# A change to a kernel

A Trainium2 kernel in raw Bass. Each change is traced through the code before it is run; then its result is given, and at the end why.

## The inputs

The reference program's inputs, by name, type and shape:

~~~text
L0_attn_X: float32 [2, 2048, 512]
L0_attn_ln_g: float32 [512]
L0_attn_ln_b: float32 [512]
L0_attn_Wq: float32 [512, 512]
L0_attn_bq: float32 [512]
L0_attn_Wk: float32 [512, 512]
L0_attn_bk: float32 [512]
L0_attn_Wv: float32 [512, 512]
L0_attn_bv: float32 [512]
L0_attn_Wo: float32 [512, 512]
L0_attn_bo: float32 [512]
L0_ffn_gate_up_packed: int32 [2816, 64]
L0_ffn_gate_up_scales: float16 [4, 2816]
L0_ffn_down_packed: int32 [512, 176]
L0_ffn_down_scales: float16 [11, 512]
~~~

## The kernel

This version passes the check below. Parts that the changes do not touch are left out, as marked.

~~~python
import concourse.bass as bass
import concourse.mybir as mybir
F32 = mybir.dt.float32
F16 = mybir.dt.float16
BF16 = mybir.dt.bfloat16
I32 = mybir.dt.int32
U16 = mybir.dt.uint16
ALU = mybir.AluOpType
ACT = mybir.ActivationFunctionType
AX = mybir.AxisListType
B, S, D, H, DH = 2, 2048, 512, 16, 32
T = B * S
I = 1408
IC = I // 128
KC = D // 128
# ... lines 16 to 29 left out
XR0 = XB0 + 8192
# ... lines 31 to 34 left out
class Signal:
    def __init__(self, nc, name, step=1):
        self.sem, self.step, self.n, self.turn = nc.alloc_semaphore(name), step, 0, {}
    def up(self, key=None):
        self.n += self.step
        if key is not None:
            self.turn[key] = self.n
        return self.sem, self.step
    def at(self, key):
        return self.sem, self.turn.get(key, 0)
    def now(self):
        return self.sem, self.n
    def mark(self, key):
        self.turn[key] = self.n
# ... lines 49 to 52 left out
        if key not in self.place:
# ... lines 54 to 62 left out
    def wait_ge(self, sem, value):
        if self.e is not None:
            assert value > 0, sem.name
            if self.seen.get(sem.name, 0) < value:
                self.seen[sem.name] = value
                self.e.wait_ge(sem, value)
    def then_inc(self, sem, value):
        return self
    def matmul(self, *a, **k):
        return self.e.matmul(*a, **k) if self.e else self
    def transpose(self, *a, **k):
        return self.e.transpose(*a, **k) if self.e else self
    def activation(self, *a, **k):
        return self.e.activation(*a, **k) if self.e else self
    def tensor_tensor(self, *a, **k):
        return self.e.tensor_tensor(*a, **k) if self.e else self
    def tensor_scalar(self, *a, **k):
        return self.e.tensor_scalar(*a, **k) if self.e else self
# ... lines 81 to 98 left out
    def dma_start(self, *a, **k):
        return self.e.dma_start(*a, **k) if self.e else self
class Prog:
    def __init__(self, nc, a):
# ... lines 103 to 105 left out
        self.dg = nc.dram_tensor("dg", [IC, 128, 1024], F16).ap()
        self.dd = nc.dram_tensor("dd", [IC, 128, 2 * D], F16).ap()
        self.dk = nc.dram_tensor("dk", [32, 4 * S], F16).ap()
        bank = [nc.alloc_psum_tensor(f"ps{i}", [128, 512], F32) for i in range(2)]
        pair = [nc.alloc_psum_tensor(f"pp{i}", [128, 2, 512], F32) for i in range(3)]
        self.b = [bank[0][:, :], bank[1][:, :]] + [pair[i][:, n, :] for i in range(3) for n in range(2)]
# ... lines 112 to 115 left out
        self.set_signals = self.sign("const_set")
        self.V = self.sign("dve_step")
# ... lines 118 to 121 left out
    def at(self, shape, dt, off):
        self.nuid += 1
        return self.nc.alloc_sbuf_tensor_at(f"sb{self.nuid}", list(shape), dt, offset=BASE + off)
    def sign(self, name, step=1):
        s = Signal(self.nc, name, step)
        self.signals.append(s)
        return s
    def constants(self):
# ... lines 130 to 135 left out
        self.idf = take([128, 128], F32, 512)
        self.idh = take([128, 128], F16, 256)
        self.idb = take([128, 128], BF16, 256)
# ... lines 139 to 142 left out
        self.mv = take([128, 4, 2], F32, 32)
        self.rr = take([128, 8], F32, 32)
        self.rs, self.r4 = self.rr[:, 0:4], self.rr[:, 4:8]
# ... lines 146 to 156 left out
    def ffn_memory(self):
        self.wg = self.at([128, IC, KC, 2, 128], F16, WG0)
        self.wd = self.at([128, IC, 2, D], F16, WD0)
        self.x1 = [self.at([128, KC, 512], F16, X0 + 8192 * i) for i in range(2)]
        self.x2 = [self.at([128, KC, 512], F16, X0 + 8192 * i + 4096) for i in range(2)]
# ... lines 162 to 164 left out
        self.h1 = [self.at([128, 512], F16, H0 + 2048 * i) for i in range(3)]
        self.h2 = [self.at([128, 512], F16, H0 + 6144 + 2048 * i) for i in range(3)]
        self.sil = [self.at([128, 512], F32, H0 + 12288 + 2048 * i) for i in range(2)]
        self.h = [self.at([128, 512], F32, H0 + 16384 + 2048 * i) for i in range(2)]
        self.xb = [self.at([128, 512], F32, XB0 + 2048 * i) for i in range(4)]
        self.xr = [self.at([128, 512], F32, XR0 + 2048 * i) for i in range(4)]
        self.marks = self.at([32, 4, 512], F16, H0)
        self.rows = self.at([16, 128], F32, XR0 + 7168)
        o = X0 + 16384
# ... lines 174 to 179 stand in the diff
        self.qs = self.at([128, 4, 2, S], F16, QS0)
        self.ks = self.at([128, 4, 2, S], F16, C0)
        self.v = self.at([128, 16, D], F32, C0 + 32768)
        o = QS0 + 32768
        self.kp = [self.at([128, 4, S], F16, KP0), self.at([128, 4, S], F16, o)]
        self.qp = [self.at([128, 4, S], F16, o + 65536 - 49152 * i) for i in range(2)]
        self.avn = self.qs[:, :, :, :].rearrange("p g a s -> p g (a s)").bitcast(F32)
def rsqrt_dve(e, p, out, x, scale, eps, mult, w, done=None, key=None):
# ... lines 188 to 190 left out
    e.tensor_scalar(v, x, scale / mult ** 2, eps / mult ** 2, ALU.mult, ALU.add).then_inc(*V.up())
# ... lines 192 to 196 left out
    e.tensor_scalar(g.bitcast(I32), t.bitcast(I32), -1.0, float(0x5F3759DF), ALU.mult, ALU.add).then_inc(*V.up())
    yield
    for n in range(3):
        e.wait_ge(*V.now())
        e.tensor_tensor(t, g, g, ALU.mult).then_inc(*V.up())
        yield
        e.wait_ge(*V.now())
        e.scalar_tensor_tensor(t, t, -0.5, v, ALU.mult, ALU.mult).then_inc(*V.up())
        yield
        e.wait_ge(*V.now())
        e.scalar_tensor_tensor(out if n == 2 else g, t, 1.5, g, ALU.add, ALU.mult).then_inc(
            *(done.up(key) if done and n == 2 else V.up()))
        yield
def norm_dve(e, p, ready, done, key, scale=1.0, eps=1e-5):
    V = p.V
    st, mv, rs, w = p.st, p.mv, p.rs, p.w4
    for tb in range(4):
        e.wait_ge(*ready)
        e.bn_stats(st[:, tb, :], p.xb[tb][:, :]).then_inc(*V.up())
        yield
        e.wait_ge(*V.now())
        e.bn_aggr(mv[:, tb, :], st[:, tb, :]).then_inc(*V.up())
        yield
    yield from rsqrt_dve(e, p, rs[:, :], mv[:, :, 1], scale, eps, 1.0, w)
    e.wait_ge(*V.now())
    for tb in range(4):
        x = p.xb[tb][:, :]
        e.tensor_scalar(x, x, mv[:, tb, 0:1], rs[:, tb:tb + 1], ALU.subtract, ALU.mult).then_inc(*done.up((*key, tb)))
        yield
class Ffn:
    def __init__(self, p, ph):
        self.p, self.ph, self.deq = p, ph, ph == 0
# ... lines 229 to 233 left out
        n = f"f{ph}_"
        self.x_in, self.res_in, self.stored = (p.sign(n + x, 16) for x in ("x_in", "res_in", "stored"))
        self.normed, self.turned = p.sign(n + "normed"), p.sign(n + "turned")
        self.x1_made, self.x2_made = p.sign(n + "x1_made"), p.sign(n + "x2_made")
        self.gu_done, self.ev_act, self.ev_dve = (p.sign(n + x) for x in ("gu_done", "ev_act", "ev_dve"))
        self.added, self.silu_done, self.h_made = (p.sign(n + x) for x in ("added", "silu_done", "h_made"))
        self.h1_made, self.h2_made, self.down_done = (p.sign(n + x) for x in ("h1_made", "h2_made", "down_done"))
        self.y_copied, self.squared, self.x_out = (p.sign(n + x) for x in ("y_copied", "squared", "x_out"))
        self.rms_root, self.isd_root = p.sign(n + "rms_root"), p.sign(n + "isd_root")
        self.rooted = p.sign(n + "rooted")
        self.isd_made, self.rms_made, self.y_scaled = (p.sign(n + x) for x in ("isd_made", "rms_made", "y_scaled"))
        self.last_h, self.last_h2 = p.sign(n + "last_h"), p.sign(n + "last_h2")
        self.final_out = p.sign(n + "final_out")
        self.ring, self.Y = Ring(p.b[0:4]), p.b[4:8]
        if self.deq:
            self.pk_in, self.sc_in, self.vec_in, self.mk_out, self.w_out = (
# ... lines 250 to 255 stand in the diff
        else:
            self.w_in = [p.sign(f"{n}w_in{i}", 16) for i in range(IC)]
        self.plan = list(self.order())
    def order(self):
        deq, ph = self.deq, self.ph
        if deq:
# ... lines 262 to 278 stand in the diff
            for i in range(IC):
                n = tt * IC + i
                for c in range(KC):
                    for u in (1, 0):
# ... lines 283 to 288 stand in the diff
                        yield "h2", n - 1
                    d = 4 * n + c - LAG
                    if d >= 0:
                        yield "down", d // 4, d % 4
                    yield from slots.get((i, c), ())
                    if first and i + 1 < IC and c < 3:
                        yield "weight", 3 * (i + 1) + c
                    if first and c == 0 and i == 0:
                        yield "decode", 2, 99
                    if first and c >= 2 and i + 3 < IC:
                        yield "decode", i + 3, 4 if c < 3 else 99
                    if tt + 1 < NT:
                        if c == 1 and i >= IC - 4 and not first:
                            yield "turn", tt + 1, i - IC + 4
                        if i == IC - 1 and first:
                            yield "turn", tt + 1, c
# ... lines 305 to 313 left out
                if deq and tt in (2, 3) and i >= 3 and i - 3 + 8 * (tt - 2) < IC:
# ... lines 315 to 324 left out
    def norm_a(self, tt):
        return [("apply", tt, tb) for tb in range(4)]
# ... lines 327 to 340 left out
    def slots(self, tt):
# ... lines 342 to 352 left out
        def every(*chunks):
            return [(i, c) for i in chunks for c in range(KC)]
        if tt + 1 < NT:
            first = self.deq and tt == 0
            steps = self.norm_v(tt + 1)
            place(steps[:4], v(6, 7) if first else v(1, 2), (1, 1, 1, 1))
            if tt:
                place([("roots", tt)] * 18, every(4, 5), (3, 3, 3, 3, 3, 3, 0, 0))
            else:
                place(steps[4:], v(8, 9) if first else v(3, 4), (4, 2, 4, 3))
            place(self.norm_a(tt + 1), a(9, 9) if first else ((5, 3), (6, 1), (6, 2), (6, 3)), (2, 2) if first else (1, 1, 1, 1))
# ... lines 364 to 372 left out
        by = self.ev_act if c == 0 or (c == 1 and u == 1) else self.ev_dve
        return by.at((tt, i, c, u))
    def bank_free(self, key):
# ... lines 376 to 378 left out
        if what == "turn":
            return self.x2_made.at(tuple(at))
        i, part = divmod(at[0], 3)
        return self.w_kept.at(at[0]) if part < 2 else self.wl_kept.at(i)
    def acc_ready(self, n, c, u):
        tt, i = divmod(n, IC)
# ... lines 385 to 387 left out
def ffn_pe(e, p, f):
    ring = f.ring
    for what, *at in f.plan:
        if what == "scales":
            e.wait_ge(*p.set_signals.at("identity"))
            e.wait_ge(*f.sc_wide.at(1))
            for t in range(22):
                k = e.transpose(p.b[4][:, 4 * t:4 * t + 4], p.sc32[0:4, 128 * t:128 * t + 128], p.idf[0:4, 0:4])
            k.then_inc(*f.sc_turned.up(0))
            for t in range(4):
                k = e.transpose(p.b[5][:, 11 * t:11 * t + 11], p.sc32[0:11, 2816 + 128 * t:2944 + 128 * t],
                                p.idf[0:11, 0:11])
            k.then_inc(*f.sc_turned.up(1))
        elif what == "turn":
            tt, c = at
            bank, before = ring.take(("turn", tt, c))
            if before:
                e.wait_ge(*f.bank_free(before))
            elif f.ph == 1:
                e.wait_ge(*p.out.y_made.at((1, 8 + c)))
            for tb in range(4):
                e.wait_ge(*f.normed.at((tt, tb)))
                k = e.transpose(bank[:, 128 * tb:128 * tb + 128], p.xb[tb][:, 128 * c:128 * c + 128], p.idf[:, :])
            k.then_inc(*f.turned.up((tt, c)))
        elif what == "weight":
            i, part = divmod(at[0], 3)
            r = at[0] % 2
            bank, before = ring.take(("weight", at[0]))
# ... lines 416 to 423 stand in the diff
            e.wait_ge(*p.set_signals.at("identity"))
            e.transpose(p.b[7][:, 0:16], p.rows[:, :], p.idf[0:16, 0:16]).then_inc(*f.vec_turned.up(0))
        elif what == "group":
            tt, i, c, u = at
            bank, before = ring.take(("group", tt, i, c, u))
            if before:
                e.wait_ge(*f.bank_free(before))
            e.wait_ge(*f.x2_made.at((tt, c)))
            if f.deq:
# ... lines 433 to 435 left out
            w = p.wg[:, IC - 1 - i, c, u, :]
            e.matmul(bank, w, p.x1[tt % 2][:, c, :], start=True, stop=False)
            e.matmul(bank, w, p.x2[tt % 2][:, c, :], start=False, stop=True).then_inc(*f.gu_done.up((tt, i, c, u)))
        elif what == "down":
# ... lines 440 to 442 left out
            c = slice(128 * tb, 128 * tb + 128)
# ... lines 444 to 446 left out
            if i == 0 and tt == 0:
                e.wait_ge(*(f.vec_kept.at(0) if f.deq else p.out.y_made.at((1, 15))))
            if f.deq:
# ... lines 450 to 454 left out
            e.matmul(y, h2[:, c], p.wd[:, i, 0, :], start=False, stop=i == IC - 1).then_inc(*f.down_done.up((n, tb)))
def widen_act(e, p, f, m):
    i, part = divmod(m, 3)
    if part == 2:
        return
    o = 384 * (i % 2) + 128 * part
# ... lines 461 to 467 stand in the diff
    for what, *at in plan:
        if what == "scales":
            e.wait_ge(*f.sc_in.at("all"))
# ... lines 471 to 476 stand in the diff
            e.activation(p.sg[:, IC:2 * IC, :].rearrange("p a b -> p (a b)"), p.b[4][:, 44:88], ACT.Copy,
                         scale=1.0 / (XS * HS)).then_inc(*f.sc_kept.up(0))
            e.wait_ge(*f.sc_turned.at(1))
            e.activation(p.sd[:, :, :].rearrange("p a b -> p (a b)"), p.b[5][:, 0:44], ACT.Copy).then_inc(
                *f.sc_kept.up(1))
        elif what == "turn":
            tt, c = at
            e.wait_ge(*f.turned.at((tt, c)))
            if tt >= 2 and c == 0:
                e.wait_ge(*f.gu_done.at((tt - 2, IC - 1, KC - 1, 1)))
            e.activation(p.x1[tt % 2][:, c, :], f.ring.of(("turn", tt, c)), ACT.Copy, scale=XS).then_inc(
                *f.x1_made.up((tt, c)))
        elif what == "scaled":
            widen_act(e, p, f, at[0])
        elif what == "weight":
            i, part = divmod(at[0], 3)
# ... lines 493 to 499 stand in the diff
            if at[0] + 2 < 3 * IC:
                widen_act(e, p, f, at[0] + 2)
        elif what == "vectors":
            e.wait_ge(*f.mk_out.at("all"))
        elif what == "evac":
            tt, i, c, u = at
# ... lines 506 to 510 left out
            if f.deq:
                e.wait_ge(*f.sc_kept.at(0))
            if c == 0:
# ... lines 514 to 517 left out
                e.activation(p.acc[u][n % 3][:, :], f.ring.of(("group", *at)), ACT.Copy, scale=s).then_inc(
                    *f.ev_act.up((tt, i, c, u)))
            else:
                if n >= 2:
                    e.wait_ge(*f.added.at(n - 2))
                e.activation(p.tmp[n % 2][:, :], f.ring.of(("group", *at)), ACT.Copy, scale=s).then_inc(
# ... lines 524 to 535 left out
        elif what == "h1":
# ... lines 537 to 540 left out
            e.activation(p.h1[n % 3][:, :], p.h[n % 2][:, :], ACT.Copy).then_inc(*f.h1_made.up(n))
        elif what == "down":
            n, tb = at
            tt, i = divmod(n, IC)
            if i == IC - 1:
                e.wait_ge(*f.down_done.at((n, tb)))
                if f.final(tt):
                    e.wait_ge(*f.squared.now())
                    e.activation(p.junk[:, :], f.Y[tb], ACT.Square, accum_out=p.ss[:, tb:tb + 1]).then_inc(
                        *f.squared.up((tt, tb)))
                    continue
# ... lines 552 to 558 stand in the diff
            e.activation(x, x, ACT.Identity, scale=p.rs[:, tb:tb + 1], bias=p.w4[:, 0, tb:tb + 1]).then_inc(
                *f.normed.up((tt, tb)))
        elif what == "last" and at[0] < NT - 1:
            tt, tb = at
            y = p.ysb[tb][:, :]
            e.wait_ge(*(f.rms_root if tt < NT - 1 else f.rms_made).at(tt))
            e.activation(y, y, ACT.Copy, scale=p.r4[:, tb:tb + 1]).then_inc(*f.y_scaled.up((tt, tb)))
        elif what == "square" and not f.final(at[0]):
            tt, tb = at
            e.wait_ge(*f.y_copied.at((tt, tb)))
            if f.squared.n:
                e.wait_ge(*f.squared.now())
            e.activation(p.junk[:, :], p.ysb[tb][:, :], ACT.Square, accum_out=p.ss[:, tb:tb + 1]).then_inc(
                *f.squared.up((tt, tb)))
# ... lines 573 to 579 stand in the diff
    for m in range(4):
        sh = 9 - 4 * m
        e.tensor_scalar(p.vv[:, m, half], u, abs(sh), 0x1E00,
                        ALU.logical_shift_left if sh >= 0 else ALU.logical_shift_right,
                        ALU.bitwise_and).then_inc(*p.V.up(("bits", i, m)))
        yield
    v = p.vv[:, :, half]
    e.wait_ge(*p.V.at(("bits", i, 3)))
    e.tensor_scalar(v, v, 0x7000, None, ALU.add).then_inc(*p.V.up(("sign", i)))
    yield
    e.wait_ge(*p.V.at(("sign", i)))
    e.tensor_scalar(v, v, 0x8E00, None, ALU.bitwise_and).then_inc(*p.V.up())
    f.decoded.turn[i] = p.V.n
    yield
def ffn_dve(e, p, f, plan, gens):
    V = p.V
    for what, *at in plan:
        if what == "stat":
            tt, tb = at
            e.wait_ge(*f.x_in.at(tt))
            e.bn_stats(p.st[:, tb, :], p.xb[tb][:, :]).then_inc(*V.up())
            e.wait_ge(*V.now())
            e.bn_aggr(p.mv[:, tb, :], p.st[:, tb, :]).then_inc(*V.up(("mv", f.ph, tt)))
        elif what == "isd":
            tt = at[0]
# ... lines 605 to 610 stand in the diff
                gens["d", i] = decode_dve(e, p, f, i)
            for _ in range(k):
                next(gens["d", i], 0)
        elif what == "turn":
            tt, c = at
            e.wait_ge(*f.x1_made.at((tt, c)))
            if tt >= 2 and c == 0:
                e.wait_ge(*f.gu_done.at((tt - 2, IC - 1, KC - 1, 1)))
            e.scalar_tensor_tensor(p.x2[tt % 2][:, c, :], f.ring.of(("turn", tt, c)), XS, p.x1[tt % 2][:, c, :],
                                   ALU.mult, ALU.subtract).then_inc(*f.x2_made.up((tt, c)))
        elif what == "weight":
            i, part = divmod(at[0], 3)
            if part == 2:
                e.wait_ge(*f.w_kept.at(at[0]))
                e.tensor_tensor(p.wd[:, i, 1, :], f.ring.of(("weight", at[0])), p.wd[:, i, 0, :],
                                ALU.subtract).then_inc(*f.wl_kept.up(i))
        elif what == "vectors":
# ... lines 628 to 630 left out
            e.tensor_scalar(p.bias[:, 2, :], p.bias[:, 2, :], SC, None, ALU.mult).then_inc(*f.vec_kept.up(1))
            e.tensor_scalar(p.bias[:, 0:2, :], p.bias[:, 0:2, :], PS, None, ALU.mult).then_inc(*f.vec_kept.up(2))
        elif what == "evac":
# ... lines 634 to 639 left out
            if f.deq:
                e.wait_ge(*f.sc_kept.at(0))
            e.wait_ge(*f.acc_ready(n, c, u))
            e.scalar_tensor_tensor(a, f.ring.of(("group", *at)), p.sg[:, IC * u + i, c:c + 1], a, ALU.mult,
# ... lines 644 to 648 left out
        elif what == "silu":
            n = at[0]
            if f.deq and n < IC:
                gate_dve(e, p, f, n)
            elif n == NT * IC - 1:
# ... lines 654 to 656 left out
                e.tensor_tensor(p.h[n % 2][:, :], p.sil[n % 2][:, :], p.acc[1][n % 3][:, :], ALU.mult).then_inc(
                    *f.last_h.up(n))
        elif what == "h2" and at[0] == NT * IC - 1:
# ... lines 660 to 662 left out
            e.tensor_tensor(p.h2[n % 3][:, :], p.h[n % 2][:, :], p.h1[n % 3][:, :], ALU.subtract).then_inc(
                *f.last_h2.up(n))
        elif what == "last" and at[0] == NT - 1:
# ... lines 666 to 670 left out
            e.scalar_tensor_tensor(x, f.Y[tb] if f.ph else p.ysb[tb][:, :], p.r4[:, tb:tb + 1], x, ALU.mult, ALU.add).then_inc(
# ... lines 672 to 682 left out
def isd_dve(e, p, f, tt):
    yield from rsqrt_dve(e, p, p.rs[:, :], p.mv[:, :, 1], 1.0, 1e-5, 1.0, p.w4)
    e.wait_ge(*p.V.now())
    e.scalar_tensor_tensor(p.w4[:, 0, :], p.mv[:, :, 0], -1.0, p.rs[:, :], ALU.mult, ALU.mult).then_inc(*f.isd_made.up(tt))
    yield
def roots_pool(e, p, f, tt):
    R, ahead = f.rooted, tt + 1 == NT
    c = slice(4, 8) if ahead and f.ph else slice(0, 8)
    v, g, t = p.w8[:, 0, c], p.w8[:, 1, c], p.w8[:, 2, c]
    e.wait_ge(*f.squared.at((tt - 1, 3)))
    if f.rooted.n:
        e.wait_ge(*f.rooted.now())
    e.tensor_scalar(p.w8[:, 0, 4:8], p.ss[:, :], 4.0 / D, 4e-6, ALU.mult, ALU.add).then_inc(*R.up())
    if not (ahead and f.ph):
        scale, eps = (1.0 + 1e-5, 1e-10) if ahead else (1.0, 1e-5)
        e.wait_ge(*p.V.at(("mv", f.ph, tt + 1)))
        e.tensor_scalar(p.w8[:, 0, 0:4], p.mv[:, :, 1], scale, eps, ALU.mult, ALU.add).then_inc(*R.up())
    yield
    e.wait_ge(*R.now())
    e.tensor_scalar(g.bitcast(I32), v.bitcast(I32), -0.5, float(0x5F3759DF), ALU.mult, ALU.add).then_inc(*R.up())
    yield
    e.wait_ge(*R.now())
    e.tensor_scalar(v, v, -0.5, None, ALU.mult).then_inc(*R.up())
    e.tensor_tensor(t, g, g, ALU.mult).then_inc(*R.up())
    yield
    for n in range(3):
        e.wait_ge(*R.now())
        e.tensor_tensor(t, t, v, ALU.mult).then_inc(*R.up())
# ... lines 711 to 715 left out
        e.tensor_tensor(p.rr[:, c] if n == 2 else g, t, g, ALU.mult).then_inc(
            *(f.rms_root.up(tt - 1) if n == 2 else R.up()))
        yield
        if n < 2:
            e.wait_ge(*R.now())
            e.tensor_tensor(t, g, g, ALU.mult).then_inc(*R.up())
            yield
    if not ahead:
        e.wait_ge(*f.rms_root.at(tt - 1))
        e.tensor_scalar(t[:, 0:4], p.mv[:, :, 0], -1.0, None, ALU.mult).then_inc(*R.up())
        yield
        e.wait_ge(*R.now())
        e.tensor_tensor(p.w4[:, 0, :], t[:, 0:4], p.rs[:, :], ALU.mult).then_inc(*f.isd_root.up(tt + 1))
        yield
def ahead_dve(e, p, f):
    q = p.qkv
    for tb in range(4):
        e.wait_ge(*q.x_in.at((0, 0)))
        e.bn_stats(p.st[:, tb, :], p.xb[tb][:, :]).then_inc(*p.V.up())
        yield
        e.wait_ge(*p.V.now())
        e.bn_aggr(p.mv[:, tb, :], p.st[:, tb, :]).then_inc(*p.V.up(("mv", 0, NT)))
        yield
    e.wait_ge(*f.rms_root.at(NT - 2))
    for tb in range(4):
        x = p.xb[tb][:, :]
        e.tensor_scalar(x, x, p.mv[:, tb, 0:1], p.rs[:, tb:tb + 1], ALU.subtract, ALU.mult).then_inc(
            *q.normed.up((0, 0, tb)))
        yield
def gate_dve(e, p, f, n):
# ... lines 746 to 749 left out
    e.tensor_tensor(p.h[n % 2][:, :], p.sil[n % 2][:, :], p.acc[1][n % 3][:, :], ALU.mult).then_inc(*f.h_made.up(n))
def constants_pool(e, p):
    c = p.set_signals
    e.memset(p.idf[:, :], 0.0).then_inc(*c.up("i0"))
# ... lines 754 to 757 left out
    e.affine_select(out=p.idf[:, :], in_=p.idf[:, :], compare_op=ALU.not_equal, fill=1.0, base=0,
# ... lines 759 to 766 left out
    e.tensor_copy(p.idh[:, :], p.idf[:, :]).then_inc(*c.up())
    e.tensor_copy(p.idb[:, :], p.idf[:, :]).then_inc(*c.up("idb"))
# ... lines 769 to 773 left out
def halves(f, n):
    if f.deq and n < IC:
        return (slice(0, 256), (n, "half")), (slice(256, 512), n)
    return (slice(0, 512), n),
def ffn_pool(e, p, f, plan):
    roots = {}
    for what, *at in plan:
        if what in ("scaled", "weight"):
            todo = [at[0]] if what == "scaled" else [at[0] + 2] if at[0] + 2 < 3 * IC else []
            for m in todo:
                i, part = divmod(m, 3)
                if part < 2:
                    continue
                o = 384 * (i % 2) + 128 * part
                v = p.vv[:, :, o:o + 128].bitcast(F16).rearrange("p b (g q) -> p g q b", g=4)
                s = p.sd[:, :, i].unsqueeze(2).unsqueeze(3).broadcast_to([128, 4, 32, 4])
                e.wait_ge(p.V.sem, f.decoded.turn.get(i, 0))
# ... lines 791 to 793 left out
                w = p.w32[m % 2][:, :, :].rearrange("p g (q b) -> p g q b", b=4)
                for g, key in ((0, (m, "half")), (2, m)):
                    g = slice(g, g + 2)
                    e.tensor_tensor(w[:, g], v[:, g], s[:, g], ALU.mult).then_inc(*f.scaled.up(key))
# ... lines 798 to 809 left out
        elif what == "silu":
            n = at[0]
            if not (f.deq and n < IC) and n < NT * IC - 1:
# ... lines 813 to 818 left out
                e.tensor_tensor(p.h[n % 2][:, :], p.sil[n % 2][:, :], p.acc[1][n % 3][:, :], ALU.mult).then_inc(
# ... lines 820 to 831 left out
        elif what == "h2" and at[0] < NT * IC - 1:
# ... lines 833 to 836 left out
            for x, key in halves(f, n):
                e.tensor_tensor(p.h2[n % 3][:, x], p.h[n % 2][:, x], p.h1[n % 3][:, x], ALU.subtract).then_inc(
                    *f.h2_made.up(key))
def weight_pieces(p, i):
    return ((p.wg[:, IC - 1 - i, :, :, :].rearrange("p a b c -> p (a b c)"), p.dg[i]),
            (p.wd[:, i, :, :].rearrange("p a b -> p (a b)"), p.dd[i]))
def ffn_load_sp(e, p, f, tt):
    if tt >= 1:
        e.wait_ge(*f.turned.at((tt - 1, KC - 1)))
    if f.ph == 1:
        e.wait_ge(*p.out.stored[tt % 4].at((tt // 4, 3)))
    for tb in range(4):
        e.dma_start(p.xb[tb][:, :], f.src[tt, tb]).then_inc(*f.x_in.up(tt))
# ... lines 850 to 863 stand in the diff
    e.dma_start(p.bvb[:, :], a["L0_attn_bv"].partition_broadcast(128)).then_inc(*f.vec_in.up())
    e.dma_start(p.bob[:, :], a["L0_attn_bo"].partition_broadcast(128)).then_inc(*f.vec_in.up("all"))
    e.wait_ge(*p.set_signals.at("marks"))
    for r in range(4):
        e.dma_start(p.dk.rearrange("p (j r s) -> p j r s", j=4, r=4)[:, :, r, :], p.marks[:, :, :]).then_inc(
            *f.mk_out.up("all"))
def ffn_sp(e, p, f, plan):
    for what, *at in plan:
# ... lines 872 to 877 left out
        elif what == "residual":
# ... lines 879 to 881 left out
            elif f.deq:
# ... lines 883 to 890 left out
        elif what == "keep":
            i = at[0]
            e.wait_ge(*f.wl_kept.at(IC - 1))
            for s, d in weight_pieces(p, i):
                e.dma_start(d, s).then_inc(*f.w_out.up("all"))
        elif what == "ahead":
            q = p.qkv
            e.wait_ge(*f.turned.at((NT - 1, KC - 1)))
            q.load_sp(e, 0, 0)
            e.wait_ge(*f.gu_done.at((0, IC - 1, KC - 1, 1)))
            for n in (1, 0, 2):
                q.weight_sp(e, 0, n)
class Qkv:
    def __init__(self, p):
        self.p = p
        self.raw = [[p.at([128, KC, D], F32, o) for o in raw]
                    for raw in ((A0 + 24576, A0 + 32768, A0 + 65536), (C0 + 24576, C0, XR0))]
        o = QS0 + 32768
        self.wh = [p.at([128, KC, D], F16, o + 8192 + 8192 * i) for i in range(3)]
        self.wl = [p.at([128, KC, D], F16, o + 12288 + 8192 * i) for i in range(3)]
# ... lines 911 to 913 left out
        self.xh = [p.at([128, KC, 512], F16, xo[i]) for i in range(2)]
        self.xl = [p.at([128, KC, 512], F16, xo[i] + 8192) for i in range(2)]
        self.x_in = p.sign("q_x_in", 16)
        self.w_in = [p.sign(f"q_w_in{n}", 16) for n in range(3)]
        names = ("normed", "turned", "xnt_made", "xh_made", "xl_made", "wh_made", "wl_made", "proj_done", "q_wide",
                 "q_hi", "q_lo", "v_made")
        (self.normed, self.turned, self.xnt_made, self.xh_made, self.xl_made, self.wh_made, self.wl_made,
         self.proj_done, self.q_wide, self.q_hi, self.q_lo, self.v_made) = (p.sign("q_" + x) for x in names)
        self.src = p.xa.rearrange("(b n t p) d -> b n t p d", b=B, t=4, p=128)
        self.ring = [Ring(p.b[2:8]) for _ in range(B)]
    def load_sp(self, e, b, tt):
# ... lines 925 to 928 left out
        for tb in range(4):
            e.dma_start(p.xb[tb][:, :], self.src[b, tt, tb]).then_inc(*self.x_in.up((b, tt)))
# ... lines 931 to 933 left out
    def norm(self, e, b, tt):
        yield from norm_dve(e, self.p, self.x_in.at((b, tt)), self.normed, (b, tt), 1.0 + 1e-5, 1e-10)
    def order(self, b):
        f = self.p.f[0]
        tail = (f.finish_a(NT - 1), f.finish_v(NT - 1), f.finish_y(NT - 1)) if b == 0 else ([], [], [])
        yield "turn", 0, 0
        yield "turn", 0, 1
        yield "split", 1, 0
        yield "turn", 0, 2
        yield "turn", 0, 3
# ... lines 944 to 951 left out
        if b == 0:
            yield from (("split", 2, c) for c in range(KC))
# ... lines 954 to 959 left out
        for tt in range(4):
# ... lines 961 to 972 left out
            if tt < 3:
                for tb in range(4):
                    yield "values", tt, tb
                    yield "turn", tt + 1, tb
# ... lines 977 to 983 left out
def qkv_project(e, p, b, tt, key, lh, ll, rh, rl):
    q = p.qkv
    bank, before = q.ring[b].take(key)
    if before:
        e.wait_ge(*q.bank_free(b, before))
    for c in range(KC):
        e.wait_ge(*q.xl_made.at((b, tt, c)))
        e.matmul(bank, lh(c), rh(c), start=c == 0, stop=False)
        e.matmul(bank, lh(c), rl(c), start=False, stop=False)
        k = e.matmul(bank, ll(c), rh(c), start=False, stop=c == KC - 1)
        if c < KC - 1:
# ... lines 995 to 997 left out
def values_pe(e, p, b, tt, tb):
    q, i, c0 = p.qkv, tt % 2, slice(128 * tb, 128 * tb + 128)
# ... lines 1000 to 1002 left out
def features_pe(e, p, b, tt, f, n):
    q, i, fs = p.qkv, tt % 2, slice(128 * f, 128 * f + 128)
# ... lines 1005 to 1007 left out
def qkv_pe(e, p, b):
    q = p.qkv
    for what, *at in q.order(b):
        if what == "turn":
# ... lines 1012 to 1015 left out
            elif b == 0:
                e.wait_ge(*p.f[0].ev_dve.at((NT - 1, IC - 1, KC - 1, 1)))
            else:
                e.wait_ge(*p.out.y_made.at((0, 15)))
            for tb in range(4):
                e.wait_ge(*q.normed.at((b, tt, tb)))
                k = e.transpose(p.b[c % 2][:, 128 * tb:128 * tb + 128], p.xb[tb][:, 128 * c:128 * c + 128], p.idf[:, :])
# ... lines 1023 to 1035 left out
def qkv_act(e, p, b):
    q = p.qkv
    for what, *at in q.order(b):
        if what == "turn":
# ... lines 1040 to 1044 left out
            elif b == 0:
                e.wait_ge(*p.f[0].w_out.at("all"))
            e.activation(q.xnt[c % 2][:, :], p.b[c % 2], ACT.Identity, scale=p.bias[:, 0, c:c + 1],
                         bias=p.bias[:, 1, c:c + 1]).then_inc(*q.xnt_made.up((b, tt, c)))
        elif what == "split":
            n, f = at
            x = slice(128 * f, 128 * f + 128)
# ... lines 1052 to 1055 left out
            e.activation(q.wh[n][:, :, x], q.raw[b][n][:, :, x], ACT.Copy, scale=PS).then_inc(*q.wh_made.up((b, n, f)))
# ... lines 1057 to 1069 left out
def qkv_dve(e, p, b):
    q = p.qkv
    gens = {}
    for what, *at in q.order(b):
        if what == "turn":
# ... lines 1075 to 1082 left out
            elif c == 0 and tt == 0 and b == 0:
                e.wait_ge(*p.f[0].w_out.at("all"))
            e.tensor_copy(q.xh[i][:, c, :], q.xnt[c % 2][:, :]).then_inc(*q.xh_made.up((b, tt, c)))
            e.wait_ge(*q.xh_made.now())
            e.tensor_tensor(q.xl[i][:, c, :], q.xnt[c % 2][:, :], q.xh[i][:, c, :], ALU.subtract).then_inc(
                *q.xl_made.up((b, tt, c)))
        elif what == "split":
            n, f = at
            x = slice(128 * f, 128 * f + 128)
            e.wait_ge(*q.wh_made.at((b, n, f)))
            e.scalar_tensor_tensor(q.wl[n][:, :, x], q.raw[b][n][:, :, x], PS, q.wh[n][:, :, x], ALU.mult,
                                   ALU.subtract).then_inc(*q.wl_made.up((b, n, f)))
# ... lines 1095 to 1114 left out
def values_dve(e, p, b, tt, tb):
    q = p.qkv
    e.wait_ge(*q.proj_done.at((b, "values", tt, tb)))
    e.scalar_tensor_tensor(p.v[:, 4 * tt + tb, :], q.ring[b].of(("values", tt, tb)), 1.0 / PS ** 2, p.bvb[:, :], ALU.mult,
# ... lines 1119 to 1126 left out
def features_pool(e, p, b, tt, f, n):
# ... lines 1128 to 1131 left out
    e.tensor_tensor(dst[:, f, 1, ts], q.q32[s][:, :], dst[:, f, 0, ts], ALU.subtract).then_inc(
# ... lines 1133 to 1142 left out
class Att:
# ... lines 1144 to 1173 left out
    def stack_sp(self, e, b, hg, x=slice(0, S), key="all"):
# ... lines 1175 to 1191 left out
        if hg < 2 and key == "all":
            e.wait_ge(*p.f[0].mk_out.at("all"))
# ... lines 1194 to 1208 left out
    def order(self, b):
        steps, banks = self.steps, self.banks[b]
        N, out, parts = len(steps), [], []
        units, turn = list(self.max_units()), 0
# ... lines 1213 to 1233 left out
        for tb in range(4):
# ... lines 1235 to 1257 left out
        while line:
# ... lines 1259 to 1265 left out
            first = 4 * n + j < 4 * m + 8
# ... lines 1267 to 1403 left out
        self.where, self.before, self.last = {}, {}, {}
# ... lines 1405 to 1407 left out
def att_bank_wait(e, p, b, key):
    t, before = p.att, p.att.banks[b].before[key]
    bank = t.banks[b].where[key]
    if before is None:
        if bank < 2:
            e.wait_ge(*p.qkv.xnt_made.at((b, 3, 2 + bank)))
# ... lines 1414 to 1423 left out
def att_pe(e, p, b):
# ... lines 1425 to 1427 left out
    for what, *at in t.plan[b]:
# ... lines 1429 to 1438 left out
        elif what == "max":
# ... lines 1440 to 1443 left out
            bank = att_bank_wait(e, p, b, ("max", *at))
# ... lines 1445 to 1452 left out
        elif what == "rows":
            hg, qt = at
            g = (4 * hg + qt) % 2
            bank = att_bank_wait(e, p, b, ("rows", *at))
# ... lines 1457 to 1461 left out
        elif what == "score":
# ... lines 1463 to 1466 left out
            bank = att_bank_wait(e, p, b, ("score", n, j))
# ... lines 1468 to 1503 left out
def att_act(e, p, b):
# ... lines 1505 to 1508 left out
    for i in range(2):
        e.activation(t.mc[i][:, :, :], p.mS[:, :].rearrange("p (a b) -> p a b", a=4), ACT.Copy, scale=0.0).then_inc(
            *t.cleared.up((b, i)))
    for what, *at in t.plan[b]:
# ... lines 1513 to 1516 left out
        elif what == "rows":
# ... lines 1518 to 1523 left out
            e.activation(p.qp[hg % 2][96:128, 0, 512 * qt:512 * qt + 512], p.b[t.banks[b].where["rows", hg, qt]][96:128, :],
                         ACT.Copy).then_inc(*t.row_kept.up((b, hg, qt)))
# ... lines 1526 to 1546 left out
        elif what == "weigh":
            n = at[0]
            hg, qt, kt = t.steps[n]
            if kt == 4 * qt + 3:
# ... lines 1551 to 1553 left out
                e.activation(p.avn[:, hg, 512 * qt:512 * qt + 512], p.b[6], ACT.Copy).then_inc(
# ... lines 1555 to 1593 left out
def invert_dve(e, p, b, hg, qt, c):
# ... lines 1595 to 1602 left out
    else:
        e.wait_ge(*V.at("inv"))
        if 4 * hg + qt:
            e.wait_ge(*t.normed.at((b, *divmod(4 * hg + qt - 1, 4))))
# ... lines 1607 to 1617 left out
def att_pool(e, p, b):
    t = p.att
    for what, *at in t.plan[b]:
# ... lines 1621 to 1628 left out
        elif what == "level":
# ... lines 1630 to 1633 left out
            e.tensor_tensor(x, x, t.rec[:, :], ALU.mult).then_inc(*t.normed.up((b, hg, qt)))
# ... lines 1635 to 1678 left out
def out_wo_act(e, p, b, c):
    o = p.out
    e.wait_ge(*o.w_in.at(b))
    e.activation(o.wraw[:, c, :], o.wraw[:, c, :], ACT.Copy, scale=PS).then_inc(*o.wh_made.up())
    e.wait_ge(*o.wh_made.now())
    e.activation(o.wh[:, c, :], o.wraw[:, c, :], ACT.Copy).then_inc(*o.wh_made.up((b, c)))
def out_wo_pool(e, p, b, c):
    o = p.out
    e.wait_ge(*o.wh_made.at((b, c)))
    e.tensor_tensor(o.wl[:, c, :], o.wraw[:, c, :], o.wh[:, c, :], ALU.subtract).then_inc(*o.low_made.up((b, "w", c)))
def out_split_act(e, p, b, q, c):
    o = p.out
    e.wait_ge(*p.att.normed.at((b, c, q)))
# ... lines 1692 to 1697 left out
    e.activation(o.ah[q % 2][:, c, :], p.avn[:, c, 512 * q:512 * q + 512], ACT.Copy).then_inc(*o.ah_made.up((b, q, c)))
def out_split_low(e, p, b, q, c, made):
    o = p.out
    e.wait_ge(*o.ah_made.at((b, q, c)))
    e.tensor_tensor(o.al[q % 2][:, c, :], p.avn[:, c, 512 * q:512 * q + 512], o.ah[q % 2][:, c, :],
                    ALU.subtract).then_inc(*made.up((b, q, c)))
# ... lines 1704 to 1706 left out
        q, tb = divmod(n, 4)
# ... lines 1708 to 1730 left out
def out_dve(e, p, b):
    o = p.out
    beside = p.qkv.norm(e, 1, 0) if b == 0 else norm_dve(e, p, p.f[1].x_in.at(0), p.f[1].normed, (0,))
    for n in range(16):
        q, tb = divmod(n, 4)
# ... lines 1736 to 1741 left out
        e.scalar_tensor_tensor(x, p.b[n % 8], 1.0 / PS ** 2, x, ALU.mult, ALU.add).then_inc(*o.y_made.up((b, n)))
# ... lines 1743 to 1750 left out
def out_sp(e, p, b):
# ... lines 1752 to 1757 left out
    else:
        e.wait_ge(*o.stored[0].at((0, 3)))
        for tb in range(4):
            e.dma_start(p.xb[tb][:, :], f.src[0, tb]).then_inc(*f.x_in.up(0))
# ... lines 1762 to 1768 left out
    else:
        e.wait_ge(*p.f[0].w_out.at("all"))
# ... lines 1771 to 1857 left out
~~~

## The check

Each version is built for the chip and then run in the instruction-level simulator with its race detector on. The run must end, and the outputs must be finite and agree with the reference within bounds. A version can fail by a data race, a semaphore race, a deadlock, NaN or inf, wrong values, a read of memory that it has not written, or a refusal by the build. The simulator fills memory that was never written with NaN and refuses most reads of bytes that still belong to an earlier tile.

## Change 1, to the kernel above

~~~diff
--- before.py
+++ after.py
@@ -174,6 +174,7 @@
         self.pk = self.at([128, IC, 192], I32, o)
         self.vv = self.at([128, 4, 768], U16, o + 8448)
         self.w32 = [self.at([128, 4, 128], F32, XR0 + 2048 * i) for i in range(2)]
+        self.w16 = [self.at([128, 4, 128], F16, XR0 + 2048 * i) for i in range(2)]
         self.sc16 = self.at([11, 2816 + 512], F16, A0 + 24576 + 13312)
         self.sc32 = self.at([11, 2816 + 512], F32, A0 + 24576)
     def attention_memory(self):
@@ -250,6 +251,7 @@
                 p.sign(n + x, 16) for x in ("pk_in", "sc_in", "vec_in", "mk_out", "w_out"))
             self.sc_wide, self.sc_turned, self.sc_kept = (p.sign(n + x) for x in ("sc_wide", "sc_turned", "sc_kept"))
             self.widened = p.sign(n + "widened")
+            self.pk_first = p.sign(n + "pk_first", 16)
             self.decoded, self.scaled, self.w_turned, self.w_kept, self.wl_kept = (
                 p.sign(n + x) for x in ("decoded", "scaled", "w_turned", "w_kept", "wl_kept"))
             self.vec_turned, self.vec_kept = p.sign(n + "vec_turned"), p.sign(n + "vec_kept")
@@ -262,17 +264,21 @@
             yield "scales",
             yield from self.norm_v(0)
             yield from self.norm_a(0)
+            yield "scales_kept",
             yield "decode", 0, 99
+            yield "turn", 0, 0
             yield "scaled", 0
             yield "scaled", 1
             yield "decode", 1, 99
-        for c in range(KC):
-            yield "turn", 0, c
+            yield "turn", 0, 1
+            yield "weight", 0
+            yield "weight", 1
+            yield "turn", 0, 2
+            yield "turn", 0, 3
+        else:
+            for c in range(KC):
+                yield "turn", 0, c
         yield "load", 1
-        if deq:
-            for m in range(3):
-                yield "weight", m
-            yield "vectors",
         for tt in range(NT):
             first = deq and tt == 0
             slots = self.slots(tt)
@@ -283,6 +289,9 @@
                         yield "group", tt, i, c, u
                     for u in (1, 0) if c == 0 else (0, 1):
                         yield "evac", tt, i, c, u
+                    if first and n == 0 and c == 0:
+                        yield "weight", 2
+                        yield "vectors",
                     if c == 1 and n:
                         yield "h1", n - 1
                     if c == 1 and n:
@@ -416,8 +425,13 @@
             if before:
                 e.wait_ge(*f.bank_free(before))
             e.wait_ge(*f.wide(at[0]))
+            if at[0] == 0:
+                e.wait_ge(*p.set_signals.at("idb"))
             for g in range(4):
-                k = e.transpose(bank[:, 128 * g:128 * g + 128], p.w32[r][:, g, :], p.idf[:, :])
+                if part < 2:
+                    k = e.transpose(bank.bitcast(F16)[:, 128 * g:128 * g + 128], p.w16[r][:, g, :], p.idh[:, :])
+                else:
+                    k = e.transpose(bank[:, 128 * g:128 * g + 128], p.w32[r][:, g, :], p.idf[:, :])
             k.then_inc(*f.w_turned.up(at[0]))
         elif what == "vectors":
             e.wait_ge(*f.vec_in.at("all"))
@@ -461,7 +475,7 @@
     e.wait_ge(p.V.sem, f.decoded.turn.get(i, 0))
     if m >= 2:
         e.wait_ge(*f.w_turned.at(m - 2))
-    e.activation(p.w32[m % 2][:, :, :].rearrange("p g (q b) -> p g q b", b=4),
+    e.activation(p.w16[m % 2][:, :, :].rearrange("p g (q b) -> p g q b", b=4),
                  p.vv[:, :, o:o + 128].bitcast(F16).rearrange("p b (g q) -> p g q b", g=4), ACT.Copy,
                  scale=16384.0).then_inc(*f.widened.up(m))
 def ffn_act(e, p, f, plan):
@@ -471,6 +485,7 @@
             e.activation(p.sc32[0:4, 0:2816], p.sc16[0:4, 0:2816], ACT.Copy).then_inc(*f.sc_wide.up(0))
             e.activation(p.sc32[0:11, 2816:3328], p.sc16[0:11, 2816:3328], ACT.Copy, scale=16384.0 * HS).then_inc(
                 *f.sc_wide.up(1))
+        elif what == "scales_kept":
             e.wait_ge(*f.sc_turned.at(0))
             e.activation(p.sg[:, 0:IC, :].rearrange("p a b -> p (a b)"), p.b[4][:, 0:44], ACT.Copy,
                          scale=1.0 / XS).then_inc(*f.sc_kept.up("gate"))
@@ -493,7 +508,8 @@
             bank = f.ring.of(("weight", at[0]))
             e.wait_ge(*f.w_turned.at(at[0]))
             if part < 2:
-                e.activation(p.wg[:, IC - 1 - i, :, part, :], bank.rearrange("p (g o) -> p g o", g=4), ACT.Copy).then_inc(
+                e.activation(p.wg[:, IC - 1 - i, :, part, :],
+                             bank.bitcast(F16)[:, 0:512].rearrange("p (g o) -> p g o", g=4), ACT.Copy).then_inc(
                     *f.w_kept.up(at[0]))
             else:
                 e.activation(p.wd[:, i, 0, :], bank, ACT.Copy).then_inc(*f.w_kept.up(at[0]))
@@ -552,7 +568,7 @@
                 if tt:
                     e.wait_ge(*f.x_out.at((tt - 1, tb)))
                 e.activation(p.ysb[tb][:, :], f.Y[tb], ACT.Copy).then_inc(*f.y_copied.up((tt, tb)))
-        elif what == "apply":
+        elif what == "apply" and (at[0] or at[1] < 2):
             tt, tb = at
             x = p.xb[tb][:, :]
             e.wait_ge(*(f.isd_root if tt > 1 else f.isd_made).at(tt))
@@ -573,7 +589,7 @@
 def decode_dve(e, p, f, i):
     half = slice(384 * (i % 2), 384 * (i % 2) + 384)
     u = p.pk[:, :, :].rearrange("p a b -> p (a b)").bitcast(U16)[:, 384 * i:384 * i + 384]
-    e.wait_ge(*f.pk_in.at("all"))
+    e.wait_ge(*(f.pk_first if i < 2 else f.pk_in).at("all"))
     if i >= 2:
         e.wait_ge(*f.wide(3 * (i - 2) + 1))
         e.wait_ge(*f.wide(3 * (i - 2) + 2))
@@ -605,6 +621,11 @@
             if ("n", tt) not in gens:
                 gens["n", tt] = isd_dve(e, p, f, tt)
             next(gens["n", tt])
+        elif what == "apply" and at[0] == 0 and at[1] >= 2:
+            x, tb = p.xb[at[1]][:, :], at[1]
+            e.wait_ge(*f.isd_made.at(0))
+            e.tensor_scalar(x, x, p.mv[:, tb, 0:1], p.rs[:, tb:tb + 1], ALU.subtract, ALU.mult).then_inc(
+                *f.normed.up((0, tb)))
         elif what == "decode":
             i, k = at
             if ("d", i) not in gens:
@@ -850,14 +871,18 @@
 def first_sp(e, p, f):
     a = p.a
     ffn_load_sp(e, p, f, 0)
-    e.dma_start(p.sc16[0:4, 0:2816], a["L0_ffn_gate_up_scales"]).then_inc(*f.sc_in.up())
-    e.dma_start(p.sc16[0:11, 2816:3328], a["L0_ffn_down_scales"]).then_inc(*f.sc_in.up("all"))
     gu = a["L0_ffn_gate_up_packed"].rearrange("(u i p) w -> u p i w", u=2, p=128)
-    for u in range(2):
-        e.dma_start(p.pk[:, :, 64 * u:64 * u + 64], gu[u]).then_inc(*f.pk_in.up())
     dn = a["L0_ffn_down_packed"].rearrange("(h p) (i w) -> h p i w", p=128, w=16)
-    for h in range(4):
-        e.dma_start(p.pk[:, :, 128 + 16 * h:144 + 16 * h], dn[h]).then_inc(*f.pk_in.up("all"))
+    for part, key in ((slice(0, 2), "first"), (slice(2, IC), "all")):
+        for u in range(2):
+            e.dma_start(p.pk[:, part, 64 * u:64 * u + 64], gu[u][:, part]).then_inc(
+                *(f.pk_first if key == "first" else f.pk_in).up())
+        for h in range(4):
+            e.dma_start(p.pk[:, part, 128 + 16 * h:144 + 16 * h], dn[h][:, part]).then_inc(
+                *(f.pk_first if key == "first" else f.pk_in).up("all"))
+        if key == "first":
+            e.dma_start(p.sc16[0:4, 0:2816], a["L0_ffn_gate_up_scales"]).then_inc(*f.sc_in.up())
+            e.dma_start(p.sc16[0:11, 2816:3328], a["L0_ffn_down_scales"]).then_inc(*f.sc_in.up("all"))
     for n, name in enumerate(("ln_g", "ln_b", "bq", "bk")):
         e.dma_start(p.rows[4 * n:4 * n + 4, :], a[f"L0_attn_{name}"].rearrange("(c p) -> c p", p=128)).then_inc(
             *f.vec_in.up())
~~~

### Trace

1. Hunks in order.
- `ffn_memory`: `w16[i]`, F16 [128,4,128], 1024 bytes, at `XR0 + 2048*i`, sharing its start with `w32[i]`.
- `Ffn.__init__`: new semaphore `pk_first`, step 16.
- `order`, head: `scales_kept` split off. Turns of tile 0 are interleaved with `scaled`, `decode` and `weight` 0 and 1.
- `order`, body: `weight 2` and `vectors` move behind the evacuations of n=0, c=0.
- `ffn_pe` weight: F16 transposes for parts 0 and 1, with `idh`, after a wait for `idb`.
- `widen_act`: writes `w16`.
- `ffn_act` scales: the reads of `p.b[4]` and `p.b[5]` move to `scales_kept`.
- `ffn_act` weight: reads the bank as F16.
- `ffn_act` apply: tile 0 keeps only tb 0 and 1.
- `decode_dve`: i<2 waits on `pk_first`.
- `ffn_dve` apply: new, tile 0, tb 2 and 3, incrementing `f.normed`.
- `first_sp`: packed loads split into rows 0:2 and 2:11, with the scale loads between them.

2. Is the memory of `w16` safe beside `w32`? m=0 writes w16[0] and m=1 writes w16[1]. m=2 (Pool) writes w32[0], m=3 (ACT) w16[1], m=4 w16[0], m=5 (Pool) w32[1]. For ACT, `if m >= 2: e.wait_ge(*f.w_turned.at(m - 2))` covers m=3 and m=4 against the PE reads of m=1 and m=2. The Pool wait stands in lines 791 to 793, left out. The bytes touched are a subset of the old ones, so no new pair arises. `rows` at `XR0 + 7168` lies beyond 4096.

3. Is the F16 transpose legal and exact? `bank.bitcast(F16)` is [128,1024], and blocks at 128*g have unit step, even length and start at byte 256*g. The Trainium skill states that a PE transpose writes the input dtype uncast, and that 2-byte pairs forming aligned words land where addressed. It clears the bank's written bits, but no accumulation is open in a ring bank at that time. ACT may read 2-byte PSUM data. The decoded pattern keeps mask 0x8E00, that is sign, two exponent bits and one mantissa bit. Times 16384 this gives 0, 0.5, up to 6, all exact in F16. Bytes 0 to 1023 of the bank are written by four transposes and read as `[:, 0:512]`. This holds.

4. Is `idh` ready? Pool copies `idh` with `c.up()` and then `idb` with `c.up("idb")`. The value of `idb` counts the `idh` increment too, so the one wait at m=0 covers both.

5. Packed loads: `pk_first` takes 2+4 DMAs, 96 in total, and its last key is 96. `pk_in` also takes six, 96. `decode_dve` of i reads U16 columns 384*i on, which is row i of `pk`. Rows 0 and 1 came under `pk_first`, rows 2 to 10 under `pk_in`. Slices are [128,2,64] and [128,2,16] on both sides for `pk_first`, [128,9,64] and [128,9,16] for `pk_in`. Full totals are awaited.

6. Ring order: turn(0,0) b0, turn(0,1) b1, weight 0 b2, weight 1 b3, turn(0,2) b0, turn(0,3) b1, group(0,0,0,1) b2, group(0,0,0,0) b3, weight 2 b0, assuming `take` cycles. PE's turn(0,2) awaits `x2_made` (0,0), which DVE makes right after decode 0. The groups await `w_kept` 0 and 1, which ACT makes before its turn(0,2). Weight 2 awaits `x2_made` (0,2). Pool makes scaled 2 at `weight 0`. Decode 2 follows at i=0, c=0 and needs wide(1) and wide(2), both earlier. No cycle comes from the reorder.

7. `scales_kept` on ACT precedes its turn(0,0), so `x2_made` (0,0) implies that b4 and b5 were read before PE reaches any group or down. The transposes into b4 and b5 come before PE's first turn, and ACT awaits `sc_turned`. `vectors` on ACT awaits `mk_out` after the evacuations of c=0, which write `acc`. The address of `acc` is left out (162 to 164), so only `h1`, written from n=1 on, can be judged against `marks`: it stays behind.

8. Operands of the new DVE apply: `mv`, `rs` and `xb[2]`, `xb[3]`. The wait `isd_made.at(0)` covers `rs`, since `isd_dve` waits `V.now()` before that increment, and the `bn_aggr` results fed it. The data accesses are sound. ACT computes x*rs - mean*rs for tb 0 and 1, equivalent in value.

9. What does its semaphore do? Before, every `f.normed` increment in phase 0 came from ACT's `activation(... ).then_inc(*f.normed.up((tt, tb)))`. Now ACT increments for tb 0 and 1, and DVE increments the same semaphore for tb 2 and 3. Both engines start on `isd_made` (0). ACT never waits for DVE's apply, and DVE never waits for ACT's. Four increments by two engines are therefore unordered.
PE waits `e.wait_ge(*f.normed.at((tt, tb)))` before each transpose of `xb[tb]`.

10. Values depend on which engine's code numbers first, and that driver is left out.
- Item by item, ACT first: keys 1, 2, 3, 4. PE's wait for 1 can be met by DVE's tb 2 while ACT is still rewriting `xb[0]`. That wait does not order the read.
- ACT's whole plan first: tb 0 and 1 get 1 and 2, later tiles 3 to 30 (T/512 = 8 tiles), DVE 31 and 32. The wait for 1 is again open to either engine. The wait for 31 at tb 2 could then never be met, since tile 1 needs later PE work.
- DVE's whole plan first: tb 2 and 3 get 1 and 2, tb 0 and 1 get 3 and 4. A value of 3 implies at least one ACT increment, so the data is safe, yet the wait for 3 can still be met with either DVE's second or ACT's second increment as the third.

11. Is there some line ordering the two? `gate_dve` uses `h_made` only for n<IC, and separate names such as `ev_act` and `ev_dve`, `isd_made` and `isd_root`, `h_made` and `last_h` keep engines apart elsewhere. `normed` has no such split. Between ACT's apply (0,1) and DVE's apply (0,2) no wait exists on either side. The question stays open in the code, so it is a fault.

12. Weighing: in each numbering PE's early wait on `f0_normed` can be met by different increments. That is reached at PE's first turn, before any hang at a later wait. A semaphore race is forecast first, with a deadlock as the second possibility under ACT-first numbering and a data race on `xb[0]` as the third. The F16 weight path and the split loads are expected to hold.

Verdict before the run: it fails with a semaphore race (chance of passing: 6 in 100).

### Result

The version failed with a semaphore race.

~~~text
SemaphoreRace: PE (I-1173) waits for semaphore $105 f0_normed >= 3, which can be met by DVE (I-18329) (incremented it to 1), DVE (I-18330) (incremented it to 2), Activation (I-24755) (incremented it to 3) and also by DVE (I-18329) (incremented it to 1), Activation (I-24755) (incremented it to 3), Activation (I-24756) (incremented it to 4): on hardware the wait may pass after either.
~~~

## Trying a fix

Step 9 found it; the message matches step 10's third case: DVE's two applies count 1 and 2, Activation's 3 and 4, and PE's wait for 3 fits either mixture. The split needs one incrementing engine per count; `p.V`, DVE's own, serves tb 2 and 3.

~~~diff
--- before.py
+++ after.py
@@ -416,5 +416,5 @@
                 e.wait_ge(*p.out.y_made.at((1, 8 + c)))
             for tb in range(4):
-                e.wait_ge(*f.normed.at((tt, tb)))
+                e.wait_ge(*(p.V.at(("apply", tb)) if f.deq and tt == 0 and tb >= 2 else f.normed.at((tt, tb))))
                 k = e.transpose(bank[:, 128 * tb:128 * tb + 128], p.xb[tb][:, 128 * c:128 * c + 128], p.idf[:, :])
             k.then_inc(*f.turned.up((tt, c)))
@@ -626,5 +626,5 @@
             e.wait_ge(*f.isd_made.at(0))
             e.tensor_scalar(x, x, p.mv[:, tb, 0:1], p.rs[:, tb:tb + 1], ALU.subtract, ALU.mult).then_inc(
-                *f.normed.up((0, tb)))
+                *p.V.up(("apply", tb)))
         elif what == "decode":
             i, k = at
~~~

In phase 0 only Activation now raises `f0_normed`, 1 and 2 for tile 0, and PE takes tb 2 and 3 from DVE's in-order count, so each wait has one meaning. No semaphore is added; later `V` values shift by two alike for all readers. The main risk is a fault in the reordered head or in left-out waits that this early stop hid, such as the vectors step beside `acc`. The traced parts make passing likelier than not. Chance of passing: 77 in 100.

The patched version passed the check.

The run confirms that `f0_normed` raised by Activation alone, with tb 2 and 3 on DVE's count, passes the check; no chip ran it. The patch removes the reported semaphore race and gives up no overlap between the two engines' applies. "The split needs one incrementing engine per count" is too strong: a wait between the two engines would also order the increments. A semaphore of its own for DVE is another place. No run tested the other hunks alone.

## Why change 1 failed

The deciding rule is the checker's: an increment that a wait did not count is safe when it is ordered after the wait, or after the increments that the wait counted. Here it was neither. Before the change, ACT raised all four in its own order.

On a chip (not run) the data looks ordered. DVE gives at most 2, so a value of 3 implies ACT's first increment, and ScalarE's queue is strict FIFO by the Trainium skill. The next wait, for 4, needs all four. Only the checker objects, and the repair makes explicit an order that counting already gave.

The trace in hindsight. The forecast was right. Step 9 decided it, by finding `f.normed` incremented by two engines with no wait between them. The third case of step 10, "tb 2 and 3 get 1 and 2, tb 0 and 1 get 3 and 4", is the numbering in the message. Steps 9 and 10 hold.

Recounted: 8 tiles, keys 31 and 32 in the hypothetical case, 96 for each packed semaphore, and 6 as the largest decoded value all hold.

The result excludes the other two numberings of step 10. The deadlock and the `xb[0]` data race that step 12 ranked behind were not reported, and the patched version passed without either. Step 6 assumed a cycling `take`, step 2 left the Pool wait unseen, and step 7 left the place of `acc` unseen. The patched version, which keeps those parts, supports them in the simulator.

To carry over. When part of a loop's work moves to another engine, check whether its `then_inc` still feeds the semaphore of the part that stayed. If nothing orders the two engines, list every set of increments that reaches each wait value, and judge separately whether the data is still ordered.
